# A change to a kernel

A Trainium2 kernel in raw Bass. Each change is traced through the code before it is run; then its result is given, and at the end why.

## The inputs

From the reference program:

~~~python
kernel_name = 'mk_gnn_ffn_d1_gnn_r8_331f6f'
~~~

The reference program's inputs, by name, type and shape:

~~~text
x: float32 [1250, 512]
src: int32 [21250]
dst: int32 [21250]
L0_gnn_W1: float32 [512, 2048]
L0_gnn_b1: float32 [2048]
L0_gnn_W2: float32 [2048, 512]
L0_gnn_b2: float32 [512]
L0_ffn_wg: float32 [512, 16]
L0_ffn_w0: float32 [16, 512, 1024]
L0_ffn_w1: float32 [16, 512, 1024]
L0_ffn_wo: float32 [16, 1024, 512]
~~~

## The kernel

This version passes the check below. Parts that the changes do not touch are left out, as marked.

~~~python
from contextlib import ExitStack
import concourse.bass as bass
from concourse import mybir
F32 = mybir.dt.float32
F32R = mybir.dt.float32r
F16 = mybir.dt.float16
BF16 = mybir.dt.bfloat16
I32 = mybir.dt.int32
ALU = mybir.AluOpType
ACT = mybir.ActivationFunctionType
AX_X = mybir.AxisListType.X
P = 128
# ... lines 13 to 15 left out
SLOTS = 224
SB = SLOTS - P
NO_NODE = 1300
def gnn_moe_kernel(nc, x, src, dst, W1, b1, W2, b2, wg, w0, w1, wo, out):
    N, D = x.shape
    H = W1.shape[1]
    NE = src.shape[0]
    X, _, M = w0.shape
    NT = -(-N // P)
    NP = NT * P
    LAST = N - (NT - 1) * P
    KT, HT, MT = D // P, H // P, M // P
    G = D // GROUP
    ET = -(-NE // P)
# ... lines 30 to 44 left out
    BMAX = (2 * N + X * SLOTS) // SLOTS
    NIDX = BMAX + 1
    NCH = [(0, 512), (512, 512), (1024, NP - 1024)]
    CCH = [(0, 512), (512, 512), (1024, N - 1024)]
    ZC = 256
    NZ = NP // ZC
    HQ = 2
    HG = HT // HQ
# ... lines 53 to 60 stand in the diff
        def sem(name):
            return ctx.enter_context(nc.semaphore(name))
# ... lines 63 to 65 left out
        def at(name, offset, shape, dt=F32):
            return nc.alloc_sbuf_tensor_at(name, shape, dt, offset=arena_base + offset)
# ... lines 68 to 86 left out
        lo_c = at("lo_c", 75744, [P, EC])
        key_c = at("key_c", 76448, [P, EC])
# ... lines 89 to 95 stand in the diff
        key_a = at("key_a", 107520, [P, 2, P])
        key_f = at("key_f", 108544, [P, 2, P])
        junk = at("junk", 109568, [P, 2, D])
        xs_r = at("xs_r", 105472, [P, NT, D], F32R)
        xs_l = at("xs_l", 125952, [P, NT, D], F32R)
# ... lines 101 to 120 left out
        xt = at("xt", 51200, [P, NT, D])
# ... lines 122 to 124 left out
        xn2 = at("xn2", 83968, [P, 2, D])
        xnT = at("xnT", 79872, [P, 2, D])
        LW = NT * X
        gate = at("gate", 71680, [P, 9, LW])
# ... lines 129 to 136 left out
        raw = [at(f"raw{i}", offset, [P, KT * 512])
               for i, offset in enumerate((146432, 154624, 162816, 130048, 138240, 71680))]
        xT_r = at("xT_r", 171008, [P, KT, SLOTS], F32R)
        xT_top = xT_r.bitcast(BF16)
        xT_l = at("xT_l", 85760, [P, KT, SLOTS], BF16)
        hT_r = at("hT_r", 174592, [P, MT, SLOTS], F32R)
        hT_top = hT_r.bitcast(BF16)
# ... lines 144 to 153 stand in the diff
        ident = sb("ident", [P, P])
        minus_half = sb("minus_half", [P, 16])
# ... lines 156 to 159 left out
        run_table = sb("run_table", [1, NW], I32)
# ... lines 161 to 165 left out
        dinv = sb("dinv", [P, NT])
# ... lines 167 to 175 left out
        tok = sb("tok", [P, NT])
        routed = sb("routed", [P, (NT + 1) * X], F16)
        upper_h = sb("upper_h", [P, P], F16)
# ... lines 179 to 188 stand in the diff
        bef = sb("bef", [1, 34])
        block_tokens = sb("block_tokens", [1, 32], I32)
        tokens_f = sb("tokens_f", [1, 32])
        over_f = sb("over_f", [1, 32])
        width_f = sb("width_f", [1, 2, 32])
# ... lines 194 to 208 stand in the diff
        dve = sem("dve")
        lo_ready, lo_turned = sem("lo_ready"), sem("lo_turned")
# ... lines 211 to 215 left out
        any_ready, any_free = sem("any_ready"), sem("any_free")
        ln_summed, ln_negated, ln_centred, ln_squared = (sem(n) for n in ("ln_summed", "ln_negated", "ln_centred", "ln_squared"))
        c_built, ct_done = sem("c_built"), sem("ct_done")
        any_built, any_taken = sem("any_built"), sem("any_taken")
# ... lines 220 to 249 left out
        st_xn = [sem("st_xn0"), sem("st_xn1")]
        exp_in = sem("exp_in")
        exp_out = sem("exp_out")
        routes = sem("routes")
# ... lines 254 to 260 stand in the diff
        xT_done = sem("xT_done")
        ld_raw = [sem(f"ld_raw{i}") for i in range(6)]
        rounded = [sem(f"rounded{i}") for i in range(6)]
        rested = [sem(f"rested{i}") for i in range(6)]
        xT_round = sem("xT_round")
        wo_used = sem("wo_used")
        g_ps, u_ps = sem("g_ps"), sem("u_ps")
        silu_done = sem("silu_done")
        h_done = sem("h_done")
        h_round = sem("h_round")
# ... lines 271 to 281 stand in the diff
        def rows(w, half):
            return lambda e: w[bass.ds(e, 1), half * HM:(half + 1) * HM, :].rearrange("o (j p) d -> p (o j) d", p=P)
        W0A, W1A, W0B, W1B, WOA, WOB = range(6)
        PLACE = ((0, 0), (1, 0), (0, 1), (1, 1), (2, 0), (2, 1))
        SOURCE = (columns(w0, 0), columns(w1, 0), columns(w0, 1), columns(w1, 1), rows(wo, 0), rows(wo, 1))
        PAIRS = MT // 2
        NARROW = 64
        REL_CONSTS, SEL_CONSTS, WINDOW_CONSTS, CONSTS = 6, 11, 16, 21
# ... lines 290 to 297 left out
        def _(sp):
            sp.wait_ge(edge_pad, 1)
            for q, e in ((2, dst), (0, src)):
                sp.dma_start(erow[:, q, :], e[0:P * P].rearrange("(j p) -> j p", p=P)).then_inc(ld_edge, 16)
                sp.dma_start(erow[0:EFULL, q + 1, :],
                             e[P * P:(P + EFULL) * P].rearrange("(j p) -> j p", p=P)).then_inc(ld_edge, 16)
                if EREST:
                    sp.dma_start(erow[EFULL:EFULL + 1, q + 1, 0:EREST],
                                 e[(P + EFULL) * P:NE].rearrange("(a p) -> a p", a=1)).then_inc(ld_edge, 16)
            sp.wait_ge(x_pad, 1)
            sp.dma_start(x_in[:, 0:NT - 1, :], x[0:(NT - 1) * P, :].rearrange("(t p) d -> p t d", p=P)).then_inc(ld_x, 16)
            sp.dma_start(x_in[0:LAST, NT - 1, :], x[(NT - 1) * P:N, :]).then_inc(ld_x, 16)
# ... lines 310 to 318 stand in the diff
            sp.wait_ge(xs_ready, NT)
            load_group(0)
            with sp.Fori(0, HG - 1) as g:
                sp.wait_ge(w1_rest, g + 1)
                sp.wait_ge(w2_rest, g + 1)
                load_group(g + 1)
            def reload(t):
                n = P if t < NT - 1 else LAST
                sp.dma_start(x_re[0:n, t % 4, :], x[t * P:t * P + n, :]).then_inc(ld_xre[t % 4], 16)
            sp.wait_ge(y_split, NT)
            for t in range(4):
                reload(t)
            sp.wait_ge(y_ps, HG * NT + 1)
            def load(piece, e):
                sp.dma_start(raw[piece][:, :].rearrange("p (k m) -> p k m", m=512), SOURCE[piece](e)).then_inc(ld_raw[piece], 16)
            for piece in (W0A, W1A, W0B):
                load(piece, 0)
# ... lines 336 to 349 stand in the diff
                    sp.wait_ge(rested[piece], b + 1)
                    load(piece, own)
            with sp.Fori(0, last_block) as b:
                load_down(b)
                nxt = sp.value_load(block_expert[0:1, bass.ds(b + 1, 1)], min_val=0, max_val=X - 1)
                for piece in (W0A, W1A, W0B, W1B):
# ... lines 356 to 366 stand in the diff
            g.memset(erow[:, :, :], NO_NODE).then_inc(edge_pad, 1)
            for edge, base in ((wlo, 0), (whi, W - 1)):
                g.iota(edge[:, :], pattern=[[W, NW]], base=base, channel_multiplier=0,
                       allow_small_or_imprecise_dtypes=True).then_inc(consts, 1)
            g.memset(upper_h[:, :], 1.0).then_inc(consts, 1)
            pool.wait_ge(consts, 3)
            g.affine_select(out=upper_h[:, :], in_=upper_h[:, :], compare_op=ALU.is_ge, fill=0.0, base=-1,
                            pattern=[[1, P]], channel_multiplier=-1).then_inc(consts, 1)
            g.memset(ones_h[:, :], 1.0).then_inc(consts, 1)
            g.iota(jcol_h[:, :], pattern=[[P, 2]], base=0, channel_multiplier=1,
                   allow_small_or_imprecise_dtypes=True).then_inc(consts, 1)
            g.iota(six[:, :], pattern=[[1, U]], base=-int(FAR), channel_multiplier=0,
                   allow_small_or_imprecise_dtypes=True).then_inc(consts, 1)
            g.memset(ident[:, :], 0.0).then_inc(consts, 1)
            pool.wait_ge(consts, 8)
            g.affine_select(out=ident[:, :], in_=ident[:, :], compare_op=ALU.not_equal, fill=1.0, base=0,
                            pattern=[[-1, P]], channel_multiplier=1).then_inc(consts, 1)
            g.iota(jcol[:, :], pattern=[[P, 2]], base=0, channel_multiplier=1,
                   allow_small_or_imprecise_dtypes=True).then_inc(consts, 1)
            g.iota(woff[:, :], pattern=[[SPREAD, NW], [0, U]], base=0, channel_multiplier=0,
                   allow_small_or_imprecise_dtypes=True).then_inc(consts, 1)
            g.iota(iota_h[:, :], pattern=[[1, HW]], base=1, channel_multiplier=0,
                   allow_small_or_imprecise_dtypes=True).then_inc(consts, 1)
            pool.wait_ge(consts, 12)
            g.tensor_copy(ident_h[:, :], ident[:, :]).then_inc(consts, 1)
            g.memset(oh_lo[:, ET:EC, :], 0.0).then_inc(consts, 1)
            g.iota(limit[0:1, 0:WHOLE], pattern=[[PACE, WHOLE]], base=LEAD - U, channel_multiplier=0,
                   allow_small_or_imprecise_dtypes=True).then_inc(consts, 1)
            g.memset(limit[0:1, WHOLE:NW], float(EC)).then_inc(consts, 1)
            g.memset(ones[:, :], 1.0).then_inc(consts, 1)
            g.memset(valid[:, :], 1.0).then_inc(consts, 1)
            g.memset(minus_half[:, :], -0.5).then_inc(consts, 1)
            g.iota(c16[:, :], pattern=[[0, NT], [-1, X]], base=X, channel_multiplier=0,
                   allow_small_or_imprecise_dtypes=True).then_inc(consts, 1)
            g.iota(bidx[:, :], pattern=[[1, 32]], base=0, channel_multiplier=0,
                   allow_small_or_imprecise_dtypes=True).then_inc(consts, 1)
            pool.wait_ge(consts, CONSTS)
            g.affine_select(out=valid[:, :], in_=valid[:, :], compare_op=ALU.is_ge, fill=0.0, base=N - 1,
                            pattern=[[-P, NT]], channel_multiplier=-1).then_inc(consts, 1)
# ... lines 406 to 418 stand in the diff
            rsqrt_degrees(0)
            rsqrt(2, small[:, 0, :], small[:, 1, :], NT)
# ... lines 421 to 424 left out
            for t in range(NT):
                rsqrt(t + 5, pow_out[:, t % 2, :], pow_in[:, t % 2, :], G + 1)
# ... lines 427 to 468 stand in the diff
            def add_row(t):
                if t >= 2:
                    act.wait_ge(ln_summed, t - 1)
                s.activation(junk[:, t % 2, :], x_in[:, t, :], ACT.Copy, accum_out=ln_sum[:, t:t + 1]).then_inc(ln_summed, 1)
            def negate():
                act.wait_ge(ln_summed, NT)
                s.activation(ln_neg[:, :], ln_sum[:, :], ACT.Copy, scale=-1.0 / D).then_inc(ln_negated, 1)
# ... lines 476 to 483 left out
            def round_xs(t):
                q = next(q for q, (a, b) in enumerate(CHUNK_TILES) if a <= t < b)
                act.wait_ge(scl_ready, q + 1)
                s.activation(xs_r[:, t, :], x_in[:, t, :], ACT.Copy, scale=scl[:, t:t + 1]).then_inc(xs_round, 1)
            EARLY = 4
            act.wait_ge(consts, CONSTS)
            s.activation(ones_r[:, :], ones[:, :], ACT.Copy).then_inc(ones_ready, 1)
# ... lines 491 to 495 left out
            with act.If(is_uneven == 1):
                with act.Fori(0, NW) as w:
                    act.wait_ge(any_built, w + 1)
                    s.activation(CT[:, :, bass.ds(w * W, W)], ps[:, 4, 0:HW].rearrange("p (a n) -> p a n", a=NT),
                                 ACT.Copy).then_inc(any_taken, 1)
# ... lines 501 to 508 left out
            with act.If(is_uneven == 0):
                for w in range(NW):
                    act.wait_ge(c_built, w + 1)
                    s.activation(CTr[:, :, windows_of(w)], ps[:, 4 + w % 2, 0:HW].rearrange("p (a n) -> p a n", a=NT),
                                 ACT.Copy).then_inc(ct_done, 1)
# ... lines 514 to 525 left out
            def round_w1(g):
                act.wait_ge(ld_w1, g * 16 + 16)
                act.wait_ge(z_ps, g * (NZ * HQ) + 1)
                s.activation(W1_r[:, :, :], raw1[:, :, :], ACT.Copy).then_inc(w1_round, 1)
            def round_w2(g):
                act.wait_ge(ld_w2, g * 16 + 16)
                act.wait_ge(y_ps, g * NT + 1)
                s.activation(W2_r[:, :, :], raw2[:, :, :], ACT.Copy).then_inc(w2_round, 1)
# ... lines 534 to 536 left out
            for lo, w in NCH:
                for m in range(KT):
                    act.wait_ge(agg_scaled, n + 1)
                    s.activation(agg_r[:, m, lo:lo + w], agg_f[:, n % 2, 0:w], ACT.Copy).then_inc(agg_round, 1)
                    n += 1
            def take_b1(g):
                s.activation(b1_now[:, :], b1c[:, bass.ds(g * HQ, HQ)], ACT.Copy).then_inc(b1_taken, 1)
                act.wait_ge(b1_taken, g + 1)
            def hidden(g, c):
                for h in range(HQ):
# ... lines 547 to 552 left out
                    s.activation(z_r[:, c % 2, h, :], z_f[:, h, :], ACT.Copy).then_inc(z_round, 1)
# ... lines 554 to 561 left out
            def round_weights(piece, n):
                act.wait_ge(ld_raw[piece], n * 16)
                m, half = PLACE[piece]
                s.activation(w_r[:, m, half, :], raw[piece][:, :], ACT.Copy).then_inc(rounded[piece], 1)
            def round_y(c):
                for t in (2 * c, 2 * c + 1):
                    act.wait_ge(y_done, (HG - 1) * NT + t + 2)
                    s.activation(y_r[:, t, :], yacc[:, t, :], ACT.Copy, scale=dinv[:, t:t + 1]).then_inc(y_round, 1)
# ... lines 570 to 574 left out
            for t in range(NT + 4):
# ... lines 576 to 578 left out
                if t >= 4:
                    act.wait_ge(xnT_ps, t - 3)
                    s.activation(xnT[:, t % 2, :], ps[:, 2 + t % 2, :], ACT.Copy).then_inc(xnT_done, 1)
# ... lines 582 to 585 left out
            s.activation(tops[:, 3, :], tops[:, 2, :], ACT.Exp).then_inc(exp_out, 1)
# ... lines 587 to 589 left out
            last_block = act.value_load(block_expert[0:1, 32:33], min_val=X - 1, max_val=BMAX - 1)
            def take_xT(b):
                act.wait_ge(g_trans, b + 2)
                s.activation(xT_r[:, :, 0:P], ps[:, 0, :].rearrange("p (k n) -> p k n", k=KT), ACT.Copy)
                s.activation(xT_r[:, :, P:SLOTS], ps[:, 1, 0:KT * SB].rearrange("p (k n) -> p k n", k=KT), ACT.Copy).then_inc(xT_round, 1)
            def gate(b, p):
                act.wait_ge(g_ps, b * PAIRS + p + 1)
                s.activation(sil[:, p % 2, :, :], ps[:, 2 + p % 2, 0:2 * SLOTS].rearrange("p (j n) -> p j n", j=2),
                             ACT.Silu).then_inc(silu_done, 1)
# ... lines 599 to 611 stand in the diff
                round_weights(WOA, b + 1)
                round_hidden(b, 0)
                gate(b, 1)
                act.wait_ge(yb_ps, b + 1)
                round_weights(WOB, b + 1)
                round_hidden(b, 1)
                for p, piece in ((2, W0A), (3, W1A)):
                    gate(b, p)
                    if not last:
                        act.wait_ge(u_ps, b * PAIRS + PAIRS // 2)
                        round_weights(piece, b + 2)
                    round_hidden(b, p)
                if not last:
                    take_xT(b + 1)
# ... lines 626 to 632 stand in the diff
                expert(b, False)
            expert(last_block, True)
        @block.vector
        def _(v):
            V = nc.vector
            steps = [0]
            def then(ins):
                steps[0] += 1
# ... lines 641 to 649 stand in the diff
            src_i, dst_i = erow[:, 0:2, :], erow[:, 2:4, :]
            for q in range(2):
# ... lines 652 to 654 left out
            v.wait_ge(consts, REL_CONSTS)
            for q in range(2):
                V.tensor_scalar(reach[:, q, :], whi[:, :], spans[:, 0, q:q + 1], None, ALU.is_ge)
            V.tensor_scalar(lo_f[:, :, :], lo_i[:, :, :], 1.0, None, ALU.add).then_inc(lo_ready, 1)
# ... lines 659 to 672 left out
            v.wait_ge(consts, SEL_CONSTS)
            V.tensor_tensor(sel[:, :, :, :].rearrange("p q w i -> p (q w) i"),
                            pos[:, :, :].rearrange("p q w -> p (q w)").unsqueeze(2).broadcast_to([P, 2 * NW, U]),
                            six[:, :].unsqueeze(1).broadcast_to([P, 2 * NW, U]), ALU.is_equal).then_inc(sel_ready, 1)
# ... lines 677 to 682 left out
            v.wait_ge(consts, WINDOW_CONSTS)
# ... lines 684 to 708 left out
            def variances():
                v.wait_ge(ln_squared, NT)
                V.tensor_scalar(small[:, 1, :], ln_sq[:, :], 1.0 / D, LN_EPS, ALU.mult, ALU.add).then_inc(rsqrt_in, 1)
            def make_scl(q):
                a, b = CHUNK_TILES[q]
                v.wait_ge(rsqrt_out, max(DINV_MADE[q], 2))
                V.tensor_tensor(scl[:, a:b], dinv[:, a:b], small[:, 0, a:b], ALU.mult).then_inc(scl_ready, 1)
# ... lines 716 to 743 left out
            with v.Else():
# ... lines 745 to 749 left out
                with v.Fori(0, NW) as w:
                    with v.Fori(0, MAXG) as i:
                        n = w * MAXG + i
                        v.wait_ge(any_free, n + 1)
# ... lines 754 to 787 left out
                V.tensor_copy(W1_b[:, :, :], raw1[:, :, :])
                V.tensor_tensor(W1_l[:, :, :], raw1[:, :, :], W1_r[:, :, :].bitcast(F32), ALU.subtract).then_inc(w1_rest, 1)
# ... lines 790 to 796 stand in the diff
            places = [(m, lo, w) for lo, w in NCH for m in range(KT)]
            def scale(n):
# ... lines 799 to 821 left out
            def add_up(g, c):
                if c == 0:
                    v.wait_ge(yacc_zero, 1)
                for t in (2 * c, 2 * c + 1):
                    v.wait_ge(y_ps, g * NT + (t + 2))
                    V.tensor_tensor(yacc[:, t, :], ps[:, t % 4, :], yacc[:, t, :], ALU.add).then_inc(y_done, 1)
# ... lines 828 to 845 left out
            def take_z(t):
                v.wait_ge(o_ps, t + 1)
                V.scalar_tensor_tensor(zn[:, t % 2, :], ps[:, 4 + t % 3, :], dinv[:, t:t + 1], b2b[:, :], ALU.mult,
                                       ALU.add).then_inc(o_read, 1)
            def make_xn(t):
                if t >= 2:
                    v.wait_ge(st_xn[t % 2], 16 * (t // 2))
# ... lines 853 to 881 left out
            def rest_weights(piece, n):
                m, half = PLACE[piece]
                v.wait_ge(rounded[piece], n)
                V.tensor_tensor(w_l[:, m, half, :], raw[piece][:, :], w_r[:, m, half, :].bitcast(F32),
                                ALU.subtract).then_inc(rested[piece], 1)
# ... lines 887 to 891 left out
            g3 = lambda j: gate[:, j, :].rearrange("p (t e) -> p t e", e=X)
            c3 = c16[:, :].rearrange("p (t e) -> p t e", e=X)
            over = lambda ap: ap.unsqueeze(2).broadcast_to([P, NT, X])
            logits = ps[:, 7, 0:LW]
            for k in range(2):
# ... lines 897 to 900 left out
                then(V.tensor_reduce(tops[:, 7, :], g3(3), AX_X, ALU.max))
                then(V.tensor_tensor(g3(4 + k), c3, over(tops[:, 7, :]), ALU.is_equal))
                if k == 0:
                    then(V.scalar_tensor_tensor(gate[:, 1, :], gate[:, 4, :], -3.0e38, logits, ALU.mult, ALU.add))
            V.tensor_tensor(tops[:, 2, :], tops[:, 1, :], tops[:, 0, :], ALU.subtract).then_inc(exp_in, 1)
            then(V.tensor_tensor(gate[:, 6, :], gate[:, 4, :], gate[:, 5, :], ALU.add))
            V.tensor_tensor(routed[:, 0:LW].rearrange("p (t e) -> p t e", e=X), g3(6), over(valid[:, :]), ALU.mult).then_inc(routes, 1)
            v.wait_ge(exp_out, 1)
# ... lines 909 to 914 stand in the diff
            def to_whole(out, value, tmp):
                then(V.tensor_scalar(tmp, value, ROUND, None, ALU.add))
                then(V.tensor_scalar(out, tmp, -ROUND, None, ALU.add))
            then(V.tensor_scalar(rt[:, 1, :], rt[:, 0, :], 1.0 / SLOTS, 0.5 - 0.5 / SLOTS, ALU.mult, ALU.add))
            to_whole(rt[:, 2, :], rt[:, 1, :], rt[:, 3, :])
            then(V.tensor_scalar(rt[:, 2, :], rt[:, 2, :], 1.0, None, ALU.max))
            by_expert = lambda a: rt[:, a, :].unsqueeze(1).broadcast_to([P, X, X])
            then(V.scalar_tensor_tensor(rt[:, 7, :], rt[:, 0, :], -float(X), rt[:, 8, :], ALU.mult, ALU.add))
# ... lines 923 to 930 left out
            to_whole(part[:, 1, :, :], part[:, 0, :, :], part[:, 2, :, :])
            then(V.scalar_tensor_tensor(part[:, 2, :, :], part[:, 1, :, :], -float(SLOTS), slotf[:, :, :], ALU.mult, ALU.add))
            blocks_of = oh_block[:, :, :].rearrange("p (k t) b -> p k t b", k=2)
            V.tensor_tensor(blocks_of, bidx[:, :].unsqueeze(1).unsqueeze(1).broadcast_to([P, 2, NT, 32]),
                            part[:, 1, :, :].unsqueeze(3).broadcast_to([P, 2, NT, 32]), ALU.is_equal)
            for k in range(2):
                for t in range(NT):
# ... lines 938 to 946 stand in the diff
            V.tensor_tensor(bt, blocks, experts(rt[0:1, 5, :]), ALU.is_ge)
            then(V.tensor_tensor(bt2, blocks, experts(rt[0:1, 4, :]), ALU.is_ge))
            then(V.tensor_tensor(bt2, bt2, bt, ALU.subtract))
            then(V.tensor_tensor(bt, bt2, experts(c16[0:1, 0:X]), ALU.mult))
            then(V.tensor_reduce(bef[0:1, 0:32], bt, AX_X, ALU.add))
            then(V.tensor_scalar(bef[0:1, 0:32], bef[0:1, 0:32], -1.0, float(X), ALU.mult, ALU.add))
# ... lines 953 to 955 left out
            V.tensor_copy(block_expert[0:1, :], bef[0:1, :]).then_inc(blocks_ready, 1)
# ... lines 957 to 970 left out
            V.tensor_copy(block_width[0:1, :], width_f[0:1, 0, :]).then_inc(tokens_known, 1)
            def take_xT(b):
# ... lines 973 to 975 left out
                V.tensor_tensor(xT_l[:, :, P:SLOTS], ps[:, 1, 0:KT * SB].rearrange("p (k n) -> p k n", k=KT),
                                xT_r[:, :, P:SLOTS].bitcast(F32), ALU.subtract).then_inc(xT_done, 1)
# ... lines 978 to 992 stand in the diff
                v.wait_ge(u_ps, b * PAIRS + p + 1)
                v.wait_ge(silu_done, b * PAIRS + p + 1)
                V.tensor_tensor(h_f[:, p % 2, :, :], ps[:, 4 + p % 2, 0:2 * SLOTS].rearrange("p (j n) -> p j n", j=2),
                                sil[:, p % 2, :, :], ALU.mult).then_inc(h_done, 1)
            def rest_hidden(b, p):
                v.wait_ge(h_done, b * PAIRS + p + 3)
# ... lines 999 to 1010 stand in the diff
                    if piece in (WOA, WOB):
                        rest_weights(piece, b + 1)
# ... lines 1013 to 1036 stand in the diff
            pe.wait_ge(consts, REL_CONSTS)
            pe.wait_ge(rel_ready, 1)
            T.matmul(ps[:, 1, 0:NW], upper_h[:, :], rel[:, 0, :], start=True, stop=True)
# ... lines 1040 to 1045 left out
            pe.wait_ge(consts, SEL_CONSTS)
# ... lines 1047 to 1056 left out
            pe.wait_ge(consts, CONSTS)
# ... lines 1058 to 1097 left out
            with pe.If(is_uneven == 1):
# ... lines 1099 to 1101 left out
                with pe.Fori(0, NW) as w:
                    pe.wait_ge(any_taken, w + 1)
# ... lines 1104 to 1106 left out
                    with pe.Fori(0, MAXG) as i:
# ... lines 1108 to 1111 left out
                        last.then_inc(any_free, 1)
                    T.matmul(ps[:, 4, 0:HW], oh_lo[:, ET, :], iota_h[:, :], start=False, stop=True).then_inc(any_built, 1)
                pe.wait_ge(any_taken, NW + 1)
# ... lines 1115 to 1122 left out
            with pe.If(is_uneven == 0):
                for w in range(NW):
                    if w % FETCH == 0:
                        firsts = nc.values_load_multi_w_load_instructions(run_table[0:1, w:w + FETCH], engines=[pe.engine],
                                                                          min_val=0, max_val=ET)[1]
# ... lines 1128 to 1241 left out
            T.matmul(ps[:, 6, 0:(NT + 1) * X].rearrange("p (t e) -> p t e", e=X), ones_h[:, :],
                     routed[:, LW:LW + X].unsqueeze(1).broadcast_to([P, NT + 1, X]), start=False, stop=True).then_inc(rank_ps, 1)
            for j in range(2 * NT):
                pe.wait_ge(place_ready, j + 1)
                T.matmul(ps[:, 7, 0:32], oh_place[:, j, 0:P], oh_block[:, j, :], start=j == 0, stop=j == 2 * NT - 1)
                last = T.matmul(ps[0:SB, 1, 0:32], oh_place[:, j, P:SLOTS], oh_block[:, j, :], start=j == 0, stop=j == 2 * NT - 1)
            last.then_inc(slots_ps, 1)
            def turn_rows(b):
                pe.wait_ge(gath_a, b * 16 + 16)
                for k in range(KT):
                    T.transpose(ps[:, 0, k * P:(k + 1) * P], grow[:, 0, k * P:(k + 1) * P], ident[:, :])
                pe.wait_ge(gath_b, b * 16 + 16)
                for k in range(KT):
                    last = T.transpose(ps[:, 1, k * SB:(k + 1) * SB], grow[0:SB, 1, k * P:(k + 1) * P], ident[0:SB, 0:SB])
                last.then_inc(g_trans, 1)
# ... lines 1257 to 1259 left out
            def expert(b, n_parts):
# ... lines 1261 to 1263 left out
                for p in range(PAIRS):
                    half = p // (PAIRS // 2)
                    if p % (PAIRS // 2) == 0:
                        for piece in ((W0A, W1A), (W0B, W1B))[half]:
                            pe.wait_ge(rested[piece], b + 1)
                    pe.wait_ge(h_done, b * PAIRS + p + 1)
# ... lines 1270 to 1287 left out
                pe.wait_ge(yb_done, b * 2 + 2)
                parts = ((6, 0, P), (7, P, SB))[:n_parts]
                for p in range(PAIRS):
                    half = p // (PAIRS // 2)
                    if p % (PAIRS // 2) == 0:
                        pe.wait_ge(rested[(WOA, WOB)[half]], b + 2)
# ... lines 1294 to 1328 left out
~~~

## The check

Each version is built for the chip and then run in the instruction-level simulator with its race detector on. The run must end, and the outputs must be finite and agree with the reference within bounds. A version can fail by a data race, a semaphore race, a deadlock, NaN or inf, wrong values, a read of memory that it has not written, or a refusal by the build. The simulator fills memory that was never written with NaN and refuses most reads of bytes that still belong to an earlier tile.

## Change 1, to the kernel above

~~~diff
--- before.py
+++ after.py
@@ -53,8 +53,7 @@
     ROUND = 1.5 * 2 ** 23
     assert NT == 10 and KT == 4 and MT == 8 and 0 < EB <= P and NE > 3 * P
     assert MAXG * U >= ET and HW < SPREAD and P % W == 0 and U * P + 1 < 4096 and WHOLE < NW and NW % FETCH == 0
-    xn_rows = nc.dram_tensor("xn_rows", [N, D], F32).ap()
-    y_rows = nc.dram_tensor("y_rows", [BMAX * SLOTS, D], F32).ap()
+    xn_rows = nc.dram_tensor("xn_rows", [N, D + X], F32).ap()
     with ExitStack() as ctx:
         def sb(name, shape, dt=F32):
             return ctx.enter_context(nc.sbuf_tensor(name, shape, dt))
@@ -89,7 +88,6 @@
         erow = at("erow", 77152, [P, 4, P], I32)
         lo_i = at("lo_i", 79200, [P, 2, P], I32)
         hi_i = at("hi_i", 80224, [P, 2, P], I32)
-        zero_row = at("zero_row", 81408, [P, D])
         x_in = at("x_in", 84992, [P, NT, D])
         wn_i = at("wn_i", 105472, [P, 2, P], I32)
         lo_f = at("lo_f", 106496, [P, 2, P])
@@ -144,10 +142,9 @@
         hT_l = at("hT_l", 181760, [P, MT, SLOTS], F32R)
         h_f = at("h_f", 188928, [P, 2, 2, SLOTS])
         sil = at("sil", 92160, [P, 2, 2, SLOTS])
-        grow = at("grow", 95744, [P, 2, D])
-        ysb = at("ysb", 99840, [P, 2, D])
-        low = at("low", 146432, [P, NT, D])
-        ygath = at("ygath", 0, [P, NT, D])
+        grow = at("grow", 95744, [P, 2, D + X])
+        part_sum = at("part_sum", 51200, [P, 2, D])
+        new_sum = at("new_sum", 55296, [P, 2, D])
         z_b = at("z_b", 192512, [P, 2, HQ, ZC], BF16)
         z_f = at("z_f", 194560, [P, 2, ZC])
         assert NZ * ZC == NP and MT * P == 2 * 512 and KT * 512 == (MT // 2) * D
@@ -179,10 +176,8 @@
         ones_h = sb("ones_h", [P, P], F16)
         place = sb("place", [P, SLOTS], F16)
         part = sb("part", [P, 3, 2, NT])
-        weight = sb("weight", [P, 2, NT])
         rt = sb("rt", [P, 10, X])
         slotf = sb("slotf", [P, 2, NT])
-        sloti = sb("sloti", [P, 2, NT], I32)
         tops = sb("tops", [P, 8, NT])
         bidx = sb("bidx", [P, 32])
         block_expert = sb("block_expert", [1, 34], I32)
@@ -194,15 +189,17 @@
         ends_f = sb("ends_f", [1, 2])
         block_width = sb("block_width", [1, 32], I32)
         part_ends = sb("part_ends", [1, 2], I32)
-        idx_all = sb("idx_all", [P, 2, NIDX], I32)
+        claim = sb("claim", [P, 3, 2, NIDX])
+        idx_all = sb("idx_all", [P, NIDX, 4], I32)
         credit = sb("credit", [P, 16])
         table_load = sb("table_load", [P, 1])
-        held = sb("held", [P, 3])
+        held = sb("held", [P, 4])
         idx_now = sb("idx_now", [P, 2], I32)
+        idx_sum = sb("idx_sum", [P, 4], I32)
+        share = sb("share", [P, 2])
+        share_next = sb("share_next", [P, 2])
         ps = ctx.enter_context(nc.psum_tensor("ps", [P, 8, 512], F32))
         consts = sem("consts")
-        zero_set = sem("zero_set")
-        y_zeroed = sem("y_zeroed")
         edge_pad, x_pad = sem("edge_pad"), sem("x_pad")
         ld_edge, ld_x, ld_w1, ld_w2, ld_small = (sem(n) for n in ("ld_edge", "ld_x", "ld_w1", "ld_w2", "ld_small"))
         ld_xre = [sem(f"ld_xre{i}") for i in range(4)]
@@ -254,7 +251,8 @@
         rank_ps = sem("rank_ps")
         slots_ready = sem("slots_ready")
         blocks_ready, tokens_known = sem("blocks_ready"), sem("tokens_known")
-        place_ready, slots_ps, rows_known = sem("place_ready"), sem("slots_ps"), sem("rows_known")
+        place_ready, slots_ps = sem("place_ready"), sem("slots_ps")
+        gates_ready, st_gates, st_x2 = sem("gates_ready"), sem("st_gates"), sem("st_x2")
         idx_ready = sem("idx_ready")
         gath_a, gath_b = sem("gath_a"), sem("gath_b")
         g_trans = sem("g_trans")
@@ -271,11 +269,8 @@
         h_split = sem("h_split")
         yb_ps = sem("yb_ps")
         yb_done = sem("yb_done")
-        st_ya, st_yb = sem("st_ya"), sem("st_yb")
-        low_got, low_added = sem("low_got"), sem("low_added")
-        high_got = [sem(f"high_got{t}") for t in range(NT)]
-        comb = sem("comb")
-        st_out = sem("st_out")
+        sum_idx, share_taken, share_ready = sem("sum_idx"), sem("share_taken"), sem("share_ready")
+        sum_got, sum_put = sem("sum_got"), sem("sum_put")
         HM = M // 2
         def columns(w, half):
             return lambda e: w[bass.ds(e, 1), :, half * HM:(half + 1) * HM].rearrange("o (k p) m -> p (o k) m", p=P)
@@ -310,9 +305,6 @@
             sp.dma_start(b1c[:, :], b1.rearrange("(h p) -> p h", p=P), allow_slow_non_contiguous=True).then_inc(ld_small, 16)
             sp.dma_start(b2b[:, :], b2.rearrange("(a d) -> a d", a=1).broadcast_to([P, D])).then_inc(ld_small, 16)
             sp.dma_start(wgs[:, :, :], wg.rearrange("(k p) e -> p k e", p=P)).then_inc(ld_small, 16)
-            sp.wait_ge(zero_set, 1)
-            sp.dma_start(y_rows[(X - 1) * SLOTS:BMAX * SLOTS, :].rearrange("(p j) d -> p j d", p=SLOTS // 2),
-                         zero_row[0:SLOTS // 2, :].unsqueeze(1).broadcast_to([SLOTS // 2, 2 * (BMAX - X + 1), D])).then_inc(y_zeroed, 16)
             def load_group(g):
                 sp.dma_start(raw1[:, :, :], W1[:, bass.ds(g * (HQ * P), HQ * P)].rearrange("(k p) h -> p k h", p=P)).then_inc(ld_w1, 16)
                 sp.dma_start(raw2[:, :, :], W2[bass.ds(g * (HQ * P), HQ * P), :].rearrange("(h p) d -> p h d", p=P)).then_inc(ld_w2, 16)
@@ -336,14 +328,20 @@
             for t in range(NT):
                 sp.wait_ge(xn_done, t + 1)
                 n = P if t < NT - 1 else LAST
-                sp.dma_start(xn_rows[t * P:t * P + n, :], xn2[0:n, t % 2, :]).then_inc(st_xn[t % 2], 16)
+                sp.dma_start(xn_rows[t * P:t * P + n, 0:D], xn2[0:n, t % 2, :]).then_inc(st_xn[t % 2], 16)
+                sp.dma_start(out[t * P:t * P + n, :], xt[0:n, t, :]).then_inc(st_x2, 16)
                 if t + 4 < NT:
                     reload(t + 4)
             sp.wait_ge(o_ps, NT)
             load(W1B, 0)
+            sp.wait_ge(gates_ready, 1)
+            gates = gate[:, 1, :].rearrange("p (t e) -> p t e", e=X)
+            sp.dma_start(xn_rows[0:(NT - 1) * P, D:D + X].rearrange("(t p) e -> p t e", p=P), gates[:, 0:NT - 1, :]).then_inc(st_gates, 16)
+            sp.dma_start(xn_rows[(NT - 1) * P:N, D:D + X], gates[0:LAST, NT - 1, :]).then_inc(st_gates, 16)
             sp.wait_ge(blocks_ready, 1)
             last_block = sp.value_load(block_expert[0:1, 32:33], min_val=X - 1, max_val=BMAX - 1)
-            sp.wait_ge(rows_known, 1)
+            sp.wait_ge(tokens_known, 1)
+            sp.wait_ge(st_gates, 32)
             def load_down(b):
                 own = sp.value_load(block_expert[0:1, bass.ds(b, 1)], min_val=0, max_val=X - 1)
                 for piece in (WOA, WOB):
@@ -356,11 +354,7 @@
                     sp.wait_ge(rested[piece], b + 1)
                     load(piece, nxt)
             load_down(last_block)
-            for t in range(NT):
-                sp.wait_ge(comb, t + 1)
-                n = P if t < NT - 1 else LAST
-                sp.dma_start(out[t * P:t * P + n, :], xt[0:n, t, :]).then_inc(st_out, 16)
-            sp.wait_ge(st_out, 16 * NT)
+            sp.wait_ge(sum_put, last_block * 32 + 32)
         @block.gpsimd
         def _(pool):
             g = nc.gpsimd
@@ -406,13 +400,14 @@
             def rsqrt(n, where, value, width):
                 pool.wait_ge(rsqrt_in, n)
                 g.tensor_tensor(where, value, minus_half[:, 0:width], ALU.pow).then_inc(rsqrt_out, 1)
-            g.iota(tok[:, :], pattern=[[P, NT]], base=0, channel_multiplier=1,
+            g.iota(tok[:, :], pattern=[[P, NT]], base=1, channel_multiplier=1,
                    allow_small_or_imprecise_dtypes=True).then_inc(consts, 1)
             g.iota(place[:, :], pattern=[[1, SLOTS]], base=0, channel_multiplier=0,
                    allow_small_or_imprecise_dtypes=True).then_inc(consts, 1)
             g.memset(routed[:, :], 0.0).then_inc(consts, 1)
             pool.wait_ge(consts, CONSTS + 4)
             g.tensor_tensor(tok[:, :], tok[:, :], valid[:, :], ALU.mult).then_inc(consts, 1)
+            g.memset(claim[:, :, :, :], 0.0).then_inc(consts, 1)
             def rsqrt_degrees(q):
                 a, b = CHUNK_TILES[q]
                 rsqrt(DINV_MADE[q], dinv[:, a:b], deg[:, a:b], b - a)
@@ -427,42 +422,58 @@
             rsqrt(NT + 5, pow_out[:, :, G], pow_in[:, :, G], 2)
             def hold(c):
                 g.tensor_tensor(held[:, c:c + 1], ones[:, 0:1], ones[:, 0:1], ALU.mult)
+            def rows_at(table, idx, a):
+                n = P if a == 0 else SB
+                return dict(in_=table, out_offset=None, in_offset=bass.IndirectOffsetOnAxis(ap=idx[0:n, a:a + 1], axis=0))
             def fetch(b):
                 pool.wait_ge(g_trans, b + 1)
-                g.tensor_copy(idx_now[:, 0:1], idx_all[:, 0, bass.ds(b, 1)]).then_inc(idx_ready, 1)
-                g.tensor_copy(idx_now[0:SB, 1:2], idx_all[0:SB, 1, bass.ds(b, 1)]).then_inc(idx_ready, 1)
-                pool.wait_ge(idx_ready, b * 2 + 2)
+                g.tensor_copy(idx_now[:, :], idx_all[:, bass.ds(b, 1), 0:2].rearrange("p o c -> p (o c)")).then_inc(idx_ready, 1)
+                pool.wait_ge(idx_ready, b + 1)
                 hold(0)
-                g.indirect_dma_start(out=grow[:, 0, :], out_offset=None, in_=xn_rows,
-                                     in_offset=bass.IndirectOffsetOnAxis(ap=idx_now[:, 0:1], axis=0)).then_inc(gath_a, 16)
-                g.indirect_dma_start(out=grow[0:SB, 1, :], out_offset=None, in_=xn_rows,
-                                     in_offset=bass.IndirectOffsetOnAxis(ap=idx_now[0:SB, 1:2], axis=0)).then_inc(gath_b, 16)
+                g.indirect_dma_start(out=grow[:, 0, :], **rows_at(xn_rows, idx_now, 0)).then_inc(gath_a, 16)
+                g.indirect_dma_start(out=grow[0:SB, 1, :], **rows_at(xn_rows, idx_now, 1)).then_inc(gath_b, 16)
+            def take_share(b):
+                own = pool.value_load(block_expert[0:1, bass.ds(b, 1)], min_val=0, max_val=X - 1)
+                pool.wait_ge(g_trans, b + 2)
+                g.tensor_copy(share_next[:, 0:1], grow[:, 0, bass.ds(own + D, 1)]).then_inc(share_taken, 1)
+                g.tensor_copy(share_next[0:SB, 1:2], grow[0:SB, 1, bass.ds(own + D, 1)]).then_inc(share_taken, 1)
+                pool.wait_ge(share_taken, b * 2 + 2)
+            def use_share(b):
+                g.tensor_copy(share[:, :], share_next[:, :]).then_inc(share_ready, 1)
+            def fetch_sums(b):
+                g.tensor_copy(idx_sum[:, :], idx_all[:, bass.ds(b, 1), :].rearrange("p o c -> p (o c)")).then_inc(sum_idx, 1)
+                pool.wait_ge(sum_idx, b + 1)
+                hold(1)
+                g.indirect_dma_start(out=part_sum[:, 0, :], **rows_at(out, idx_sum, 0)).then_inc(sum_got, 16)
+                g.indirect_dma_start(out=part_sum[0:SB, 1, :], **rows_at(out, idx_sum, 1)).then_inc(sum_got, 16)
+            def put_sums(b, last):
+                for a, n in ((0, P), (1, SB)):
+                    pool.wait_ge(yb_done, b * 2 + 3 + a)
+                    if not last:
+                        hold(2 + a)
+                    g.indirect_dma_start(out=out, out_offset=bass.IndirectOffsetOnAxis(ap=idx_sum[0:n, 2 + a:3 + a], axis=0),
+                                         in_=new_sum[0:n, a, :], in_offset=None, bounds_check=N - 1, oob_is_err=False).then_inc(sum_put, 16)
             pool.wait_ge(slots_ready, 1)
             pool.wait_ge(st_xn[0], 16 * (NT // 2))
             pool.wait_ge(st_xn[1], 16 * (NT // 2))
+            pool.wait_ge(st_gates, 32)
             fetch(0)
+            pool.wait_ge(st_x2, 16 * NT)
+            pool.wait_ge(slots_ready, 2)
+            fetch_sums(0)
             pool.wait_ge(blocks_ready, 1)
             last_block = pool.value_load(block_expert[0:1, 32:33], min_val=X - 1, max_val=BMAX - 1)
-            with pool.Fori(0, last_block + 1) as b:
-                fetch(b + 1)
-            pool.wait_ge(rows_known, 1)
-            for piece in (W0A, W1A, W0B):
-                pool.wait_ge(rested[piece], last_block + 1)
-            pool.wait_ge(st_ya, last_block * 16 + 16)
-            pool.wait_ge(st_yb, last_block * 16 + 16)
-            hold(1)
-            for t in range(NT):
-                n = P if t < NT - 1 else LAST
-                g.indirect_dma_start(out=low[0:n, t, :], out_offset=None, in_=y_rows,
-                                     in_offset=bass.IndirectOffsetOnAxis(ap=sloti[0:n, 0, t:t + 1], axis=0)).then_inc(low_got, 16)
-            pool.wait_ge(u_ps, last_block * PAIRS + PAIRS)
-            pool.wait_ge(st_ya, last_block * 16 + 32)
-            pool.wait_ge(st_yb, last_block * 16 + 32)
-            hold(2)
-            for t in range(NT):
-                n = P if t < NT - 1 else LAST
-                g.indirect_dma_start(out=ygath[0:n, t, :], out_offset=None, in_=y_rows,
-                                     in_offset=bass.IndirectOffsetOnAxis(ap=sloti[0:n, 1, t:t + 1], axis=0)).then_inc(high_got[t], 16)
+            take_share(0)
+            use_share(0)
+            fetch(1)
+            with pool.Fori(0, last_block) as b:
+                take_share(b + 1)
+                fetch(b + 2)
+                put_sums(b, False)
+                use_share(b + 1)
+                pool.wait_ge(sum_put, b * 32 + 32)
+                fetch_sums(b + 1)
+            put_sums(last_block, True)
         @block.scalar
         def _(act):
             s = nc.scalar
@@ -599,13 +610,6 @@
             def round_hidden(b, p):
                 act.wait_ge(h_done, b * PAIRS + p + 3)
                 s.activation(hT_r[:, 2 * p:2 * p + 2, :], h_f[:, p % 2, :, :], ACT.Copy).then_inc(h_round, 1)
-            def store_rows(b):
-                act.wait_ge(yb_ps, b + 2)
-                act.wait_ge(st_ya, b * 16 + 16)
-                s.activation(ysb[:, 0, :], ps[:, 6, :], ACT.Copy).then_inc(yb_done, 1)
-                act.wait_ge(yb_done, b * 2 + 4)
-                act.dma_start(y_rows[bass.ds(b * SLOTS, P), :], ysb[:, 0, :]).then_inc(st_ya, 16)
-                act.dma_start(y_rows[bass.ds(b * SLOTS + P, SB), :], ysb[0:SB, 1, :]).then_inc(st_yb, 16)
             def expert(b, last):
                 gate(b, 0)
                 act.wait_ge(wo_used, b + 1)
@@ -626,7 +630,6 @@
                     act.wait_ge(u_ps, b * PAIRS + PAIRS)
                     for piece in (W0B, W1B):
                         round_weights(piece, b + 2)
-                store_rows(b)
             take_xT(0)
             s.activation(table_load[:, 0:1], dinv[:, 0:1], ACT.Silu)
             with act.Fori(0, last_block) as b:
@@ -641,9 +644,8 @@
                 ins.then_inc(dve, 1)
                 v.wait_ge(dve, steps[0])
             V.memset(x_in[:, NT - 1, :], 0.0).then_inc(x_pad, 1)
-            V.memset(zero_row[:, :], 0.0).then_inc(zero_set, 1)
             V.memset(st6[:, :, :], 0.0).then_inc(h_done, 2)
-            for j, (free, n) in enumerate(((any_free, 1), (any_taken, 1), (g_trans, 1), (yb_done, 2), (st_ya, 16), (st_yb, 16),
+            for j, (free, n) in enumerate(((any_free, 1), (any_taken, 1), (g_trans, 1), (yb_done, 2),
                                             (y_done, 1), (wo_used, 1), (yb_ps, 1), (rested[WOA], 1), (rested[WOB], 1), (z_ps, 1), (z_done, 2), (y_ps, 1))):
                 V.memset(credit[:, j:j + 1], 0.0).then_inc(free, n)
             v.wait_ge(ld_edge, 16 * (6 if EREST else 4))
@@ -790,7 +792,6 @@
             def rest_w2(g):
                 v.wait_ge(w2_round, g + 1)
                 V.tensor_tensor(W2_l[:, :, :], raw2[:, :, :], W2_r[:, :, :].bitcast(F32), ALU.subtract).then_inc(w2_rest, 1)
-            v.wait_ge(y_zeroed, 16)
             rest_w1(0)
             rest_w2(0)
             v.wait_ge(dinv_rows, 3)
@@ -909,6 +910,9 @@
             then(V.tensor_scalar(tops[:, 4, :], tops[:, 3, :], 1.0, None, ALU.add))
             then(V.reciprocal(tops[:, 5, :], tops[:, 4, :]))
             then(V.tensor_tensor(tops[:, 6, :], tops[:, 5, :], tops[:, 3, :], ALU.mult))
+            V.tensor_tensor(g3(2), g3(4), over(tops[:, 5, :]), ALU.mult)
+            then(V.tensor_tensor(g3(3), g3(5), over(tops[:, 6, :]), ALU.mult))
+            V.tensor_tensor(g3(1), g3(2), g3(3), ALU.add).then_inc(gates_ready, 1)
             chosen = gate[:, 4:6, :]
             v.wait_ge(rank_ps, 1)
             then(V.tensor_copy(rt[:, 0, :], ps[:, 6, LW:LW + X]))
@@ -938,9 +942,14 @@
                     V.tensor_scalar(oh_place[:, k * NT + t, :], place[:, :], part[:, 2, k, t:t + 1], tok[:, t:t + 1],
                                     ALU.is_equal, ALU.mult).then_inc(place_ready, 1)
             v.wait_ge(slots_ps, 1)
-            V.tensor_copy(idx_all[:, 0, :], ps[:, 7, 0:NIDX])
-            V.tensor_copy(idx_all[0:SB, 1, :], ps[0:SB, 1, 0:NIDX]).then_inc(slots_ready, 1)
+            V.tensor_copy(claim[:, 0, 0, :], ps[:, 7, 0:NIDX])
+            then(V.tensor_copy(claim[0:SB, 0, 1, :], ps[0:SB, 1, 0:NIDX]))
+            table = lambda c: idx_all[:, :, 2 * c:2 * c + 2].rearrange("p n c -> p c n")
+            V.tensor_scalar(table(0), claim[:, 0, :, :], -1.0, 0.0, ALU.add, ALU.max).then_inc(slots_ready, 1)
             then(V.tensor_tensor(rt[:, 5, :], rt[:, 4, :], rt[:, 2, :], ALU.add))
+            V.tensor_scalar(claim[:, 1, :, :], claim[:, 0, :, :], 0.0, N + 1.0, ALU.is_equal, ALU.mult)
+            then(V.tensor_scalar(claim[:, 2, :, :], claim[:, 0, :, :], -1.0, None, ALU.add))
+            V.tensor_tensor(table(1), claim[:, 1, :, :], claim[:, 2, :, :], ALU.add).then_inc(slots_ready, 1)
             bt, bt2 = btab[:, :, :], btab2[:, :, :]
             blocks = bidx[0:1, :].unsqueeze(2).broadcast_to([1, 32, X])
             experts = lambda row: row.unsqueeze(1).broadcast_to([1, 32, X])
@@ -978,15 +987,6 @@
             take_xT(0)
             for piece in (W0B, W1B):
                 rest_weights(piece, 1)
-            then(V.tensor_tensor(part[:, 0, 0, :], slotf[:, 0, :], slotf[:, 1, :], ALU.is_lt))
-            then(V.tensor_scalar(part[:, 0, 1, :], part[:, 0, 0, :], -1.0, 1.0, ALU.mult, ALU.add))
-            V.tensor_tensor(part[:, 1, 0, :], slotf[:, 0, :], slotf[:, 1, :], ALU.min)
-            V.tensor_tensor(part[:, 1, 1, :], slotf[:, 0, :], slotf[:, 1, :], ALU.max)
-            for k in range(2):
-                V.tensor_tensor(part[:, 2, 0, :], tops[:, 5, :], part[:, 0, k, :], ALU.mult)
-                then(V.tensor_tensor(part[:, 2, 1, :], tops[:, 6, :], part[:, 0, 1 - k, :], ALU.mult))
-                then(V.tensor_tensor(weight[:, k, :], part[:, 2, 0, :], part[:, 2, 1, :], ALU.add))
-            V.tensor_copy(sloti[:, :, :], part[:, 1, :, :]).then_inc(rows_known, 1)
             v.wait_ge(blocks_ready, 1)
             last_block = v.value_load(block_expert[0:1, 32:33], min_val=X - 1, max_val=BMAX - 1)
             def gated(b, p):
@@ -999,12 +999,6 @@
                 v.wait_ge(h_round, b * PAIRS + p + 1)
                 V.tensor_tensor(hT_l[:, 2 * p:2 * p + 2, :], h_f[:, p % 2, :, :], hT_r[:, 2 * p:2 * p + 2, :].bitcast(F32),
                                 ALU.subtract).then_inc(h_split, 1)
-            def add_low():
-                for t in range(NT):
-                    n = P if t < NT - 1 else LAST
-                    v.wait_ge(low_got, 16 * NT)
-                    V.scalar_tensor_tensor(xt[0:n, t, :], low[0:n, t, :], weight[0:n, 0, t:t + 1], xt[0:n, t, :], ALU.mult,
-                                           ALU.add).then_inc(low_added, 1)
             def expert(b, last):
                 for p, piece in enumerate((WOA, WOB, W0A, W1A)):
                     gated(b, p)
@@ -1013,24 +1007,19 @@
                     elif not last:
                         rest_weights(piece, b + 2)
                     rest_hidden(b, p)
-                if last:
-                    add_low()
-                else:
+                if not last:
                     take_xT(b + 1)
                     for piece in (W0B, W1B):
                         rest_weights(piece, b + 2)
                 v.wait_ge(yb_ps, b + 2)
-                v.wait_ge(st_yb, b * 16 + 16)
-                V.tensor_copy(ysb[0:SB, 1, :], ps[0:SB, 7, :]).then_inc(yb_done, 1)
+                v.wait_ge(share_ready, b + 1)
+                v.wait_ge(sum_got, b * 32 + 32)
+                for a, n in ((0, P), (1, SB)):
+                    V.scalar_tensor_tensor(new_sum[0:n, a, :], ps[0:n, 6 + a, :], share[0:n, a:a + 1], part_sum[0:n, a, :],
+                                           ALU.mult, ALU.add).then_inc(yb_done, 1)
             with v.Fori(0, last_block) as b:
                 expert(b, False)
             expert(last_block, True)
-            for t in range(NT):
-                n = P if t < NT - 1 else LAST
-                v.wait_ge(low_added, t + 1)
-                v.wait_ge(high_got[t], 16)
-                V.scalar_tensor_tensor(xt[0:n, t, :], ygath[0:n, t, :], weight[0:n, 1, t:t + 1], xt[0:n, t, :], ALU.mult,
-                                       ALU.add).then_inc(comb, 1)
         @block.tensor
         def _(pe):
             T = nc.tensor
~~~

### Trace

1. Hunks in order.
- DRAM: `xn_rows` widened to `D + X`; `y_rows` gone.
- Arena: `zero_row`, `ysb`, `low`, `ygath` gone; `grow` widened at 95744; `part_sum` at 51200, `new_sum` at 55296.
- `sb`: `weight` and `sloti` gone; `claim`, `idx_sum`, `share`, `share_next` new; `idx_all` is now `[P, NIDX, 4]`; `held` has 4 columns.
- Semaphores: the `zero`, `st_ya`/`st_yb`, `low`/`high`, `comb`, `st_out` and `rows_known` names go; `gates_ready`, `st_gates`, `st_x2`, `sum_idx`, `share_taken`, `share_ready`, `sum_got`, `sum_put` come.
- SP: stores xt to `out` early, stores gates into columns D.., ends on `sum_put`.
- Pool: `tok` base is 1; `claim` memset; gathers, shares, sums and scatters per block.
- ScalarE: `store_rows` gone.
- VectorE: gate table, index tables, combination into `new_sum`; the old combination is removed.

2. Removed names. `st_ya`/`st_yb` were waited for in `store_rows`, in the vector tail and by Pool; all those printed waits are removed, credits included. `y_zeroed` and `zero_set` lose both sides. `rows_known` had waits on SP and Pool, both removed. No printed wait is orphaned.

3. Arena space. With X = 16, `grow` takes 2*528*4 = 4224 bytes, 95744 to 99968, 128 bytes into the freed `ysb`. `sil` is 2*2*224*4 = 3584 bytes from 92160, ending at 95744, so it is clear. `part_sum` is 4096 bytes, 51200 to 55296, and `new_sum` runs to 59392, both inside `xt` (51200 to 71680). Does xt still have readers? The `out` stores do, and Pool runs `pool.wait_ge(st_x2, 16 * NT)` before `fetch_sums(0)`. Ten stores give 160. Closed for the printed readers; the lines writing xt are left out. Whatever left-out buffer may occupy the 128 extra bytes cannot be checked.

4. Gates. `g3(2)` and `g3(3)` precede a `then` wait, and `g3(1)` is their sum with `gates_ready`. The one-hots 4 and 5 meet weights tops 5 and 6. SP waits for `gates_ready` and stores tiles 0..8 and the LAST rows. WOB's raw buffer at 71680 covers `gate`; would its load overwrite the source? `sp.wait_ge(st_gates, 32)` precedes `load_down`, and `tokens_known` comes after VectorE's printed gate reads. Closed.

5. Indices. `tok` becomes token + 1, at most N, which is under 2048 and exact in F16. An empty slot claims 0. Gather index is max(claim - 1, 0). Scatter index for an empty slot is N + 1 + (0 - 1) = N, and `bounds_check=N - 1` drops it. A filled slot gives its token. Tokens are unique within one expert's block, so the duplicate-index warning that the Trainium skill's DMA page gives for a scatter is not met; the dropped ones write nothing.

6. `claim[SB:P, 0, 1, :]` is not written by VectorE. `g.memset(claim[:, :, :, :], 0.0)` writes it on Pool, long before. The ordering to VectorE goes through later Pool increments such as `rsqrt_out`, which `make_scl` waits for. The memset is issued ahead of `rsqrt_degrees(0)`, so this rests on the later increments. `idx_all` is then written for all 128 partitions in both column pairs: `table(0)` and `table(1)` are `[P, 2, NIDX]`.

7. Fetch. `fetch(0)` needs `g_trans` 1 (credit), copies `idx_now[:, :]` whole, waits for `idx_ready` 1, gathers. `fetch(1)` needs 2, set by `turn_rows(0)`. In the loop at b = 0: `take_share(1)` waits for `g_trans` 3, `fetch(2)` for 3. At the last trip, b = last - 1, `fetch(last + 1)` reads column at most BMAX, inside NIDX. `take_share(b)` precedes `fetch(b + 1)`, and `share_taken` b*2 + 2 orders its read of `grow` before the new gather.

8. Could this cycle? VectorE and ScalarE call `take_xT(b + 1)` at the end of expert b, and that already needed `turn_rows(b + 1)`, whose gather was issued one trip earlier. Pool then waits for `yb_done` b*2 + 3 and + 4: credit 2, then two vector increments per block, so 3 and 4 for b = 0. PE waits for b*2 + 2. VectorE waits for `share_ready` b + 1 and `sum_got` b*32 + 32, both issued before Pool waits for that block. No cycle.

9. Sum buffers. `part_sum` is overwritten by `fetch_sums(b + 1)` only after `sum_put` b*32 + 32, which follows `yb_done`. `new_sum` of b + 1 waits for `sum_got`, issued after that same wait. `idx_sum` likewise. The two scatters of one block are both in flight on one semaphore, but the only waits are for the full 32 per block, and their rows differ. The read of `out` for b + 1 follows both scatters, as the DMA page's warning on dependent DMAs asks.

10. Operand coverage of the share path. Writers of `share_next`: `g.tensor_copy(share_next[:, 0:1], grow[:, 0, ...])` covers 128 partitions of column 0. `g.tensor_copy(share_next[0:SB, 1:2], grow[0:SB, 1, ...])` covers SB = 224 - 128 = 96 partitions of column 1. Reader: `g.tensor_copy(share[:, :], share_next[:, :])`, all 128 partitions of both columns. So partitions 96..127 of column 1 are read. Who writes them? `share_next = sb("share_next", [P, 2])` is its own tensor; the added Pool memset names `claim` only, and the printed VectorE memsets are `x_in`, `st6` and `credit`. The name is new, so no left-out unchanged line writes it.

11. Does this reach the output? VectorE reads `share[0:n, a:a + 1]` with n = 96 for a = 1, so the unwritten values stay out of `new_sum`. Values of `out` would be right, but `use_share(0)` itself reads 32 words of never-written memory on every schedule, before any sum is combined. Column 1 elsewhere is sliced to `0:SB`, or prefilled as in `claim`; here neither holds.

12. Remaining operands. The combination reads one PSUM tensor, one pointer scalar and one SBUF tensor, legal for VectorE. Pool's compute operands are all SBUF. `held` column 3 exists. The end wait `last_block * 32 + 32` matches the scatter count.

13. Weighing. Waits, credits, indices and buffer reuse close on printed lines. The one fault certain on every schedule is the full-width copy in `use_share(0)`, reading partitions 96..127 of `share_next` column 1. Forecast: the simulator stops there for a read of unwritten memory; the residual doubt is whether a plain copy of those NaN-filled bytes, unused later, is refused or labelled as NaN.

Verdict before the run: it reads memory that it has not written, or goes out of bounds (chance of passing: 17 in 100).

### Result

The version read memory that it had not written, or went out of bounds.

~~~text
RuntimeError: Attempt to read data for sbuf tensor share_next (id: 139) accessed memory that's partially uninitialized
~~~

## Trying a fix

Steps 10 and 11 found it: the message's `share_next` is partly uninitialized in column 1, partitions 96..127, which `use_share` reads. A repair must copy only written rows; slicing does so without a memset. Two signalled copies need the wait `b * 2 + 2`.

~~~diff
--- before.py
+++ after.py
@@ -440,5 +440,6 @@
                 pool.wait_ge(share_taken, b * 2 + 2)
             def use_share(b):
-                g.tensor_copy(share[:, :], share_next[:, :]).then_inc(share_ready, 1)
+                g.tensor_copy(share[:, 0:1], share_next[:, 0:1]).then_inc(share_ready, 1)
+                g.tensor_copy(share[0:SB, 1:2], share_next[0:SB, 1:2]).then_inc(share_ready, 1)
             def fetch_sums(b):
                 g.tensor_copy(idx_sum[:, :], idx_all[:, bass.ds(b, 1), :].rearrange("p o c -> p (o c)")).then_inc(sum_idx, 1)
@@ -1013,5 +1014,5 @@
                         rest_weights(piece, b + 2)
                 v.wait_ge(yb_ps, b + 2)
-                v.wait_ge(share_ready, b + 1)
+                v.wait_ge(share_ready, b * 2 + 2)
                 v.wait_ge(sum_got, b * 32 + 32)
                 for a, n in ((0, P), (1, SB)):
~~~

Each copy now reads exactly what `take_share` wrote and waited for, and VectorE reads only `share[0:n, a:a + 1]`. The count is two per block, and the next block's copies follow both `yb_done` waits, so neither buffer nor count is passed early. The remaining risk is a second fault in the scatters or sums, which the first stop hid; the printed orders there close, so passing is likely. Chance of passing: 77 in 100.

The patched version passed the check.

The pass confirms that the slices end the refused read and that two increments fit `b * 2 + 2`; a chip was not run. It cures the read, keeps the change, and gives up the single copy and single increment per block. "A repair must copy only written rows" is too strong: writing rows 96 to 127 beforehand would also do. The printed code still shows no wait on the `claim` memset's own increment.

## Why change 1 failed

The rule comes from the stated check: a plain copy's read that touches never-written SBUF is refused, even if only some of its bytes are unwritten and nothing uses them later. The earlier kernel had no tensor for shares: it weighted the rows on VectorE with `weight`, which was computed there over its full height, so no ragged column of shares was staged.

On a chip the copy would move arbitrary bits into `share` on partitions 96 to 127 of column 1. VectorE reads only `share[0:n, a:a + 1]` with n = 96 there, so by the code no output depends on them. Only the checker objects; no chip run shows it.

The trace in hindsight. Step 10 decided it, and step 11 placed it; both hold. The result settles the doubt in step 13: a plain copy of unused bytes is refused as a read of unwritten memory. Step 6 said openly that the order of the `claim` memset before VectorE rests on the increments of later Pool instructions, such as `rsqrt_out`. The patched version leaves that as it was and passes. Step 3 left the last 128 bytes of `grow`, which reach past its old end, and the writers of `xt` open. The trace named no second fault, and the run of the patched version showed none.

To carry over. When a change adds a tensor whose parts are written over different partition ranges, compare the written ranges with the range of every read, a whole-tensor copy included. A later slice that discards the extra partitions does not make the copy's own read legal for the checker.
